# A change to a kernel

A Trainium2 kernel in Tile for eight cores. Each change is traced through the code before it is run; then its result is given, and at the end why.

## The inputs

From the reference program:

~~~python
kernel_name = 'mk_xattn_ffn_d2_seqx_r2_599342'
~~~

The reference program's inputs, by name, type and shape, before any split over the cores:

~~~text
x: bfloat16 [8, 100, 512]
ctx_1024: bfloat16 [8, 722, 512]
L0_xattn_w_q: bfloat16 [512, 512]
L0_xattn_w_k: bfloat16 [512, 512]
L0_xattn_w_v: bfloat16 [512, 512]
L0_xattn_w_o: bfloat16 [512, 512]
L0_ffn_gate_w: bfloat16 [8, 512]
L0_ffn_balance_bias: bfloat16 [8]
L0_ffn_w1: bfloat16 [8, 1024, 512]
L0_ffn_w2: bfloat16 [8, 512, 1024]
L1_xattn_Wq: bfloat16 [512, 512]
L1_xattn_bq: bfloat16 [512]
L1_xattn_Wk: bfloat16 [512, 512]
L1_xattn_bk: bfloat16 [512]
L1_xattn_Wv: bfloat16 [512, 512]
L1_xattn_bv: bfloat16 [512]
L1_xattn_Wo: bfloat16 [512, 512]
L1_xattn_bo: bfloat16 [512]
L1_ffn_Wg: bfloat16 [8, 512]
L1_ffn_ln_scale: bfloat16 [8, 512]
L1_ffn_ln_bias: bfloat16 [8, 512]
L1_ffn_W1: bfloat16 [8, 512, 128]
L1_ffn_b1: bfloat16 [8, 128]
L1_ffn_W2: bfloat16 [8, 128, 512]
L1_ffn_b2: bfloat16 [8, 512]
~~~

## The kernel

This version passes the check below.

~~~python
from concourse import mybir, bass
from concourse.masks import make_identity
BF = mybir.dt.bfloat16
F32 = mybir.dt.float32
U32 = mybir.dt.uint32
AF = mybir.ActivationFunctionType
OP = mybir.AluOpType
AX = mybir.AxisListType
ET = mybir.EngineType
CORES = ("core_a", "core_b", "hbm")
T = 100
D = 512
NK = 722
NKP = 768
KL = NK - 640
HK = 361
NH = 16
E = 8
GROUPS = [list(range(8))]
SCALE = 1.0 / (32.0 ** 0.5)
SHIFT = 32.0
SUM_LO, SUM_HI = 1e-28, 1e34
def input_shard_spec():
    return {
        "x": (CORES, None, None),
        "ctx_1024": (CORES, None, None),
        "L0_ffn_w1": (CORES, None, None),
        "L0_ffn_w2": (CORES, None, None),
    }
def kernel(tc, ins, outs):
    nc = tc.nc
    with tc.sbuf_pool(name="sb", bufs=1) as sb, \
         tc.sbuf_pool(name="rot", bufs=2) as rot, \
         tc.psum_pool(name="ps", bufs=1) as ps, \
         tc.manual_schedule(engines={ET.PE, ET.Activation, ET.DVE, ET.Pool}):
        body(tc, nc, ins, outs, sb, rot, ps)
def body(tc, nc, ins, outs, sb, rot, ps):
    def one(shape=(128, 512), dt=F32):
        return ps.tile(list(shape), dt, name="one", tag="one", bufs=3)
    def two():
        return ps.tile([128, 2, 512], F32, name="two", tag="two", bufs=2)
    turn_no = [0]
    def flat():
        turn_no[0] += 1
        return two()[:, 0, :] if turn_no[0] % 5 in (2, 4) else one()[:]
    def load_t(src, rows, name):
        t = sb.tile([128, src.shape[-1] // 128, rows], BF, name=name)
        nc.sync.dma_start_transpose(out=t[:], in_=src)
        return t
    ctx = ins["ctx_1024"]
    CA = 368
    ctxT = sb.tile([128, 4, NKP], BF, name="ctxT")
    nc.sync.dma_start_transpose(out=ctxT[:, :, 0:CA], in_=ctx[0, 0:CA, :])
    wk0 = [load_t(ins["L0_xattn_w_k"][0:256, :], 256, "wk0a")]
    xb = sb.tile([T, D], BF, name="xb")
    nc.scalar.dma_start(out=xb[:], in_=ins["x"][0])
    ct2 = sb.tile([2, D], BF, name="ct2")
    nc.scalar.dma_start(out=ct2[:], in_=ctx[0, 720:722, :])
    nc.sync.dma_start_transpose(out=ctxT[:, :, CA:720], in_=ctx[0, CA:720, :])
    wq0 = [load_t(ins["L0_xattn_w_q"][0:256, :], 256, "wq0a")]
    wk0.append(load_t(ins["L0_xattn_w_k"][256:512, :], 256, "wk0b"))
    wq0.append(load_t(ins["L0_xattn_w_q"][256:512, :], 256, "wq0b"))
    wv0 = load_t(ins["L0_xattn_w_v"][:, :], 512, "wv0")
    wo0 = load_t(ins["L0_xattn_w_o"][:, :], 512, "wo0")
    wv1 = load_t(ins["L1_xattn_Wv"][:, :], 512, "wv1")
    w1T = load_t(ins["L0_ffn_w1"][0], 1024, "w1T")
    w2T = load_t(ins["L0_ffn_w2"][0], 512, "w2T")
    wk1 = load_t(ins["L1_xattn_Wk"][:, :], 512, "wk1")
    wq1 = load_t(ins["L1_xattn_Wq"][:, :], 512, "wq1")
    wo1 = load_t(ins["L1_xattn_Wo"][:, :], 512, "wo1")
    W1f = sb.tile([128, E, 4, 128], BF, name="W1f")
    W2f = sb.tile([128, E, D], BF, name="W2f")
    nc.scalar.preload_act_table_set("natural_log_exp_and_others")
    ident = sb.tile([128, 128], BF, name="ident")
    make_identity(nc, ident[:])
    ones = sb.tile([128, 512], BF, name="ones")
    nc.vector.memset(ones[:], 1.0)
    nc.vector.memset(ctxT[:, :, NK:NKP], 0.0)
    pts = [sb.tile([128, 12, 128], BF, name=f"pt{i}") for i in range(6)]
    for t in pts:
        nc.vector.memset(t[:, :, T:128], 0.0)
    small = sb.tile([32, D], BF, name="small")
    for i, nm in enumerate(("L0_ffn_gate_w", "L1_ffn_Wg", "L1_ffn_ln_scale", "L1_ffn_ln_bias")):
        nc.gpsimd.dma_start(out=small[8 * i:8 * i + 8, :], in_=ins[nm][:, :])
    small2 = sb.tile([20, 128], BF, name="small2")
    for i, nm in enumerate(("L1_xattn_bq", "L1_xattn_bk", "L1_xattn_bv")):
        nc.gpsimd.dma_start(out=small2[4 * i:4 * i + 4, :], in_=ins[nm][:].rearrange("(a b) -> a b", b=128))
    nc.gpsimd.dma_start(out=small2[12:20, :], in_=ins["L1_ffn_b1"][:, :])
    k0, k1 = [sb.tile([128, 4, NKP], BF, name=n) for n in ("k0", "k1")]
    v0, v1 = [sb.tile([128, 6, NH, 33], BF, name=n) for n in ("v0", "v1")]
    for k in (k0, k1):
        nc.gpsimd.memset(k[:, :, NK:NKP], 0.0)
    for v in (v0, v1):
        nc.gpsimd.memset(v[:, :, :, 32:33], 1.0)
    bo_all = sb.tile([T, D], BF, name="bo_all")
    nc.gpsimd.dma_start(out=bo_all[:], in_=ins["L1_xattn_bo"][:].rearrange("(a b) -> a b", a=1).to_broadcast([T, D]))
    b2 = sb.tile([8, D], BF, name="b2")
    nc.gpsimd.dma_start(out=b2[:], in_=ins["L1_ffn_b2"][:, :])
    bal = sb.tile([1, E], BF, name="bal")
    nc.gpsimd.dma_start(out=bal[:], in_=ins["L0_ffn_balance_bias"][:].rearrange("(a b) -> a b", a=1))
    iota8 = sb.tile([T, E], F32, name="iota8")
    nc.gpsimd.iota(iota8[:], pattern=[[1, E]], base=0, channel_multiplier=0, allow_small_or_imprecise_dtypes=True)
    def warm(n):
        p = one()
        for i in range(n):
            nc.tensor.matmul(p[:], lhsT=ones[:, 0:128], rhs=ones[:], start=True, stop=True)
    def ln_stats(stats):
        mv = rot.tile([T, 2], F32, name="bnmv")
        nc.vector.bn_aggr(mv[:], stats[:].rearrange("p a b -> p (a b)"))
        lv = rot.tile([T, 1], F32, name="bnlv")
        nc.scalar.activation(lv[:], mv[:, 1:2], AF.Ln, bias=1e-5)
        rstd = rot.tile([T, 1], F32, name="rstd")
        nc.scalar.activation(rstd[:], lv[:], AF.Exp, scale=-0.5)
        return mv, rstd
    def ln_apply(src, mv, rstd, xh):
        nc.vector.tensor_scalar(xh[:], src, mv[:, 0:1], rstd[:], op0=OP.subtract, op1=OP.mult)
    def transpose_x(xh, xT, strided=False):
        p = one([128, 4, T], BF)
        for k in range(4):
            s = xh[:, bass.ds(k, 128, step=4)] if strided else xh[:, k * 128:(k + 1) * 128]
            nc.tensor.transpose(p[:, k, :], s, ident[0:T, 0:T])
        nc.vector.tensor_copy(xT[:], p[:])
    def q_piece(q, xT, w, wo, o, n, bias):
        p = one([128, n, T])
        for i in range(n):
            for k in range(4):
                nc.tensor.matmul(p[:, i, :], lhsT=w[:, k, wo + 128 * i:wo + 128 * i + 128], rhs=xT[:, k, :],
                                 start=(k == 0), stop=(k == 3))
        if bias is None:
            nc.vector.tensor_copy(q[:, o:o + n, :], p[:])
        else:
            nc.vector.tensor_tensor(q[:, o:o + n, :], p[:], bias[:, o:o + n].unsqueeze(2).to_broadcast([128, n, T]),
                                    op=OP.add)
    def k_mm(c, w, wo):
        p = one()
        for k in range(4):
            nc.tensor.matmul(p[:, 0:HK], lhsT=w[:, k, wo:wo + 128], rhs=ctxT[:, k, HK * c:HK * c + HK],
                             start=(k == 0), stop=(k == 3))
        return p
    def k_ev(kT, o, c, p, bias, eng):
        dst = kT[:, o, HK * c:HK * c + HK]
        if bias is None:
            nc.vector.tensor_copy(dst, p[:, 0:HK])
        elif eng == "act":
            nc.scalar.activation(dst, p[:, 0:HK], AF.Identity, bias=bias[:, o:o + 1])
        else:
            nc.vector.tensor_scalar(dst, p[:, 0:HK], bias[:, o:o + 1], None, op0=OP.add)
    def k_piece(kT, o, w, wo, bias, eng):
        for c in range(2):
            k_ev(kT, o, c, k_mm(c, w, wo), bias, eng)
    def v_mm(i, w, p=None, ks=range(4)):
        if p is None:
            p = one()
        for k in ks:
            nc.tensor.matmul(p[:], lhsT=ctxT[:, k, 128 * i:128 * i + 128], rhs=w[:, k, :], start=(k == 0),
                             stop=(k == 3))
        return p
    def v_ev(v, i, p, eng):
        dst = v[:, i, :, 0:32]
        src = p[:].rearrange("p (h d) -> p h d", d=32)
        if eng == "act":
            nc.scalar.copy(dst, src)
        else:
            nc.vector.tensor_copy(dst, src)
    class Attn:
        def __init__(self, l, qT, kT, v, w, resid, vbias, strided):
            self.l, self.qT, self.kT, self.v, self.w = l, qT, kT, v, w
            self.resid, self.vbias, self.strided = resid, vbias, strided
            self.oT = sb.tile([128, 4, T], BF, name="oT" + l)
            self.at = sb.tile([T, NH, 32], BF, name="at" + l)
            self.rec = sb.tile([T, NH], F32, name="rec" + l)
            self.xo = sb.tile([T, D], F32, name="xo" + l)
            self.xh = sb.tile([T, D], BF, name="xh" + l)
            self.xT = sb.tile([128, 4, T], BF, name="xT" + l)
        def scores(self, p, split=()):
            g, jj = p // 2, 2 * (p % 2)
            pt = pts[p % 6]
            banks, tiles = {}, {}
            for j in range(2):
                if j in split:
                    banks[j] = [one(), one()]
                else:
                    tiles[j] = two()
                    banks[j] = [tiles[j][:, c, :] for c in range(2)]
            for i in range(6):
                for j in range(2):
                    rows = slice(32 * (jj + j), 32 * (jj + j) + 32)
                    c, s = divmod(i, 3)
                    nc.tensor.matmul(banks[j][c][:, s * T:(s + 1) * T], lhsT=self.kT[rows, g, 128 * i:128 * i + 128],
                                     rhs=self.qT[rows, g, :], start=True, stop=True)
            for j in range(2):
                if j in split:
                    for c in range(2):
                        nc.scalar.activation(pt[:, 6 * j + 3 * c:6 * j + 3 * c + 3, 0:T],
                                             banks[j][c][:, 0:3 * T].rearrange("p (s t) -> p s t", s=3), AF.Exp,
                                             bias=-SHIFT, scale=SCALE)
                else:
                    nc.scalar.activation(pt[:, 6 * j:6 * j + 6, 0:T].rearrange("p (c s) t -> p c s t", c=2),
                                         tiles[j][:, :, 0:3 * T].rearrange("p c (s t) -> p c s t", s=3), AF.Exp,
                                         bias=-SHIFT, scale=SCALE)
        SEG = ((0, 8), (8, 12), (12, 16))
        def values(self, p):
            if p == 6:
                self.acc = one([128, 4, 33])
            elif p in (0, 4):
                self.acc = ps.tile([128, 8, 33], F32, name="acc", tag="acc", bufs=1)
            base = {0: 0, 1: 0, 2: 8, 3: 12}[p // 2] if p >= 4 else 0
            for j in range(2):
                h = 2 * p + j
                for i in range(6):
                    r = KL if i == 5 else 128
                    nc.tensor.matmul(self.acc[:, h - base, :], lhsT=pts[p % 6][0:r, 6 * j + i, :],
                                     rhs=self.v[0:r, i, h, :], start=(i == 0), stop=(i == 5))
        def normalize(self, seg):
            a, b = self.SEG[seg]
            o = self.acc
            nc.vector.reciprocal(self.rec[:, a:b], o[0:T, 0:b - a, 32])
            nc.vector.tensor_tensor(self.at[:, a:b, :], o[0:T, 0:b - a, 0:32],
                                    self.rec[:, a:b].unsqueeze(2).to_broadcast([T, b - a, 32]), op=OP.mult)
        def turn(self, g, n):
            p = one([128, n, T], BF)
            flat = self.at[:].rearrange("t h d -> t (h d)")
            for i in range(n):
                nc.tensor.transpose(p[:, i, :], flat[:, (g + i) * 128:(g + i + 1) * 128], ident[0:T, 0:T])
            dst = self.oT[:, g:g + n, :]
            if self.vbias is None:
                nc.vector.tensor_copy(dst, p[:])
            else:
                nc.vector.tensor_tensor(dst, p[:], self.vbias[:, g:g + n].unsqueeze(2).to_broadcast([128, n, T]),
                                        op=OP.add)
        def count(self):
            junk = rot.tile([T, NH], F32, name="junk")
            cnt = rot.tile([T, 2], F32, name="cnt")
            nc.vector.tensor_scalar(junk[:], self.rec[:], 1.0 / SUM_HI, 0.0, op0=OP.is_lt, op1=OP.add,
                                    accum_out=cnt[:, 0:1])
            nc.vector.tensor_scalar(junk[:], self.rec[:], 1.0 / SUM_LO, 0.0, op0=OP.is_gt, op1=OP.add,
                                    accum_out=cnt[:, 1:2])
            self.cb = rot.tile([T, 2], BF, name="cntb")
            nc.vector.tensor_copy(self.cb[:], cnt[:])
        def flag(self):
            p = one()
            for c in range(2):
                nc.tensor.matmul(p[0:1, 0:1], lhsT=ones[0:T, 0:1], rhs=self.cb[:, c:c + 1], start=(c == 0),
                                 stop=(c == 1))
            fl = sb.tile([1, 1], mybir.dt.int32, name="flag" + self.l)
            nc.vector.tensor_copy(fl[:], p[0:1, 0:1])
            return fl
        def o_start(self):
            self.ph = [two(), two()]
            for half in range(2):
                for n, r in enumerate(self.resid):
                    nc.tensor.matmul(self.ph[half][0:T, 0, 0:256], lhsT=ident[0:T, 0:T],
                                     rhs=r[:, 256 * half:256 * half + 256], start=(n == 0), stop=False)
        def o_part(self, g, half):
            cols = slice(256 * half, 256 * half + 256)
            nc.tensor.matmul(self.ph[half][0:T, 0, 0:256], lhsT=self.oT[:, g, :], rhs=self.w[:, g, cols],
                             start=False, stop=(g == 3))
        def o_first(self):
            self.o_start()
            for half in range(2):
                for g in range(2):
                    self.o_part(g, half)
        def o_second(self, gs=(2, 3)):
            self.stats = rot.tile([T, 2, 6], F32, name="bnst")
            for half in range(2):
                cols = slice(256 * half, 256 * half + 256)
                for g in gs:
                    self.o_part(g, half)
                p = self.ph[half][0:T, 0, 0:256]
                nc.vector.bn_stats(self.stats[:, half, :], p)
                nc.scalar.copy(self.xo[:, cols], p)
        def norm_a(self):
            self.mv, self.rstd = ln_stats(self.stats)
        def norm_b(self):
            ln_apply(self.xo[:], self.mv, self.rstd, self.xh)
        def norm_c(self):
            transpose_x(self.xh, self.xT, self.strided)
        def true_max(self):
            flat = self.at[:].rearrange("t h d -> t (h d)")
            with tc.For_i(0, 4) as g:
                gs = bass.ds(g, 1)
                qg = rot.tile([128, T], BF, name="qg_fb", bufs=1)
                kg = rot.tile([128, NK], BF, name="kg_fb", bufs=1)
                vg = rot.tile([128, 6, 4, 33], BF, name="vg_fb", bufs=1)
                ag = rot.tile([T, 128], BF, name="ag_fb", bufs=1)
                nc.vector.tensor_copy(qg[:], self.qT[:, gs, :].rearrange("p a t -> p (a t)"))
                nc.vector.tensor_copy(kg[:], self.kT[:, gs, 0:NK].rearrange("p a t -> p (a t)"))
                nc.vector.tensor_copy(vg[:], self.v[:, :, bass.ds(4 * g, 4), :])
                for j in range(4):
                    rows = slice(32 * j, 32 * j + 32)
                    p = two()
                    for c in range(2):
                        nc.tensor.matmul(p[0:T, c, 0:HK], lhsT=qg[rows, :], rhs=kg[rows, HK * c:HK * c + HK],
                                         start=True, stop=True)
                    nm = rot.tile([T, 1], F32, name="nm_fb")
                    nc.vector.tensor_reduce(out=nm[:], in_=p[0:T, :, 0:HK], axis=AX.XY, op=OP.max, negate=True)
                    nc.vector.tensor_scalar(nm[:], nm[:], SCALE, None, op0=OP.mult)
                    pr = rot.tile([T, NK], BF, name="pr_fb", bufs=1)
                    sm = rot.tile([T, 1], F32, name="sm_fb")
                    nc.scalar.activation(pr[:].rearrange("p (c t) -> p c t", c=2), p[0:T, :, 0:HK], AF.Exp,
                                         bias=nm[:], scale=SCALE, accum_out=sm[:])
                    nc.vector.reciprocal(sm[:], sm[:])
                    pT = one([128, 6, T], BF)
                    for i in range(6):
                        r = KL if i == 5 else 128
                        nc.tensor.transpose(pT[0:r, i, :], pr[:, 128 * i:128 * i + r], ident[0:T, 0:T])
                    pTs = rot.tile([128, 6, T], BF, name="pTs_fb", bufs=1)
                    nc.vector.tensor_copy(pTs[:, 0:5, :], pT[:, 0:5, :])
                    nc.vector.tensor_copy(pTs[0:KL, 5, :], pT[0:KL, 5, :])
                    o = one()
                    for i in range(6):
                        r = KL if i == 5 else 128
                        nc.tensor.matmul(o[0:T, 0:32], lhsT=pTs[0:r, i, :], rhs=vg[0:r, i, j, 0:32],
                                         start=(i == 0), stop=(i == 5))
                    nc.vector.tensor_scalar(ag[:, rows], o[0:T, 0:32], sm[:], None, op0=OP.mult)
                nc.vector.tensor_copy(flat[:, bass.ds(128 * g, 128)], ag[:])
            self.turn(0, 2)
            self.turn(2, 2)
            self.o_first()
            self.o_second()
            self.norm_a()
            self.norm_b()
        def fallback(self, fl):
            bad = nc.values_load(fl[0:1, 0:1], min_val=0, max_val=1 << 20, skip_runtime_bounds_check_because="count")
            with tc.If(bad != 0):
                self.true_max()
    warm(9)
    q0 = sb.tile([128, 4, T], BF, name="q0")
    xha = sb.tile([T, D], BF, name="xha")
    xTa = sb.tile([128, 4, T], BF, name="xTa")
    sta = rot.tile([T, 2, 6], F32, name="bnst")
    for c in range(2):
        nc.vector.bn_stats(sta[:, c, :], xb[:, 256 * c:256 * c + 256])
    mva, rsa = ln_stats(sta)
    ln_apply(xb[:], mva, rsa, xha)
    pk = [k_mm(0, wk0[0], 0), k_mm(0, wk0[0], 128)]
    pct = one([128, 4, 2], BF)
    for k in range(4):
        nc.tensor.transpose(pct[:, k, :], ct2[:, k * 128:(k + 1) * 128], ident[0:2, 0:2])
    nc.vector.tensor_copy(ctxT[:, :, 720:722], pct[:])
    k_ev(k0, 0, 0, pk[0], None, "dve")
    transpose_x(xha, xTa)
    k_ev(k0, 1, 0, pk[1], None, "dve")
    k_ev(k0, 0, 1, k_mm(1, wk0[0], 0), None, "dve")
    q_piece(q0, xTa, wq0[0], 0, 0, 2, None)
    k_ev(k0, 1, 1, k_mm(1, wk0[0], 128), None, "dve")
    a0 = Attn("0", q0, k0, v0, wo0, [xb], None, False)
    a0.scores(0)
    k_piece(k0, 2, wk0[1], 0, None, "dve")
    a0.scores(1)
    q_piece(q0, xTa, wq0[1], 0, 2, 2, None)
    k_ev(k0, 3, 0, k_mm(0, wk0[1], 128), None, "dve")
    a0.scores(2)
    k_ev(k0, 3, 1, k_mm(1, wk0[1], 128), None, "dve")
    v_ev(v0, 0, v_mm(0, wv0), "dve")
    a0.scores(3)
    for i in (1, 2):
        v_ev(v0, i, v_mm(i, wv0), "dve")
    a0.scores(4)
    for i in (3, 4):
        v_ev(v0, i, v_mm(i, wv0), "dve")
    a0.scores(5)
    v_ev(v0, 5, v_mm(5, wv0), "dve")
    p = one([128, 4, 32], BF)
    for k in range(4):
        nc.tensor.transpose(p[:, k, :], small[:, k * 128:(k + 1) * 128], ident[0:32, 0:32])
    smT = sb.tile([128, 4, 32], BF, name="smT")
    nc.scalar.copy(smT[:], p[:])
    p = one([128, 4, 32], BF)
    for k in range(4):
        nc.tensor.transpose(p[:, k, :], small[:, bass.ds(k, 128, step=4)], ident[0:32, 0:32])
    smTs = sb.tile([128, 4, 32], BF, name="smTs")
    nc.scalar.copy(smTs[:], p[:])
    p = one([128, 32], BF)
    nc.tensor.transpose(p[:, 0:20], small2[:], ident[0:20, 0:20])
    s2T = sb.tile([128, 20], F32, name="s2T")
    nc.scalar.copy(s2T[:], p[:, 0:20])
    a0.values(0)
    a0.values(1)
    a0.scores(6)
    a0.values(2)
    a0.values(3)
    a0.normalize(0)
    v_ev(v1, 0, v_mm(0, wv1), "dve")
    a0.scores(7)
    a0.values(4)
    a0.values(5)
    a0.turn(0, 2)
    a0.normalize(1)
    a0.values(6)
    a0.o_first()
    a0.values(7)
    a0.normalize(2)
    a0.turn(2, 1)
    for half in range(2):
        a0.o_part(2, half)
    a0.turn(3, 1)
    a0.count()
    pv = v_mm(1, wv1, None, (0, 1))
    a0.o_second((3,))
    v_mm(1, wv1, pv, (2, 3))
    a0.norm_a()
    v_ev(v1, 1, pv, "act")
    fl0 = a0.flag()
    a0.norm_b()
    v_ev(v1, 2, v_mm(2, wv1), "act")
    a0.fallback(fl0)
    a0.norm_c()
    x1, xT1 = a0.xo, a0.xT
    xall = sb.tile([128, E, 4 * T], BF, name="xall")
    with tc.collective(replica_groups=GROUPS, shared_outs=[xall[:]], sems=1) as cc:
        (recv,) = cc.sems
        inc = cc.remote_dma_broadcast_einops(xall[:], xT1[:].rearrange("p k t -> p (k t)"), remote_sem=recv,
                                             repeat="R p f -> S p R f")
        cc.wait_inc(recv, inc, acquire=[xall[:]])
    lg0 = sb.tile([T, E], F32, name="lg0")
    p = one()
    for k in range(4):
        nc.tensor.matmul(p[0:T, 0:E], lhsT=xT1[:, k, :], rhs=smT[:, k, 0:8], start=(k == 0), stop=False)
    nc.tensor.matmul(p[0:T, 0:E], lhsT=ones[0:1, 0:T], rhs=bal[:], start=False, stop=True)
    nc.vector.tensor_copy(lg0[:], p[0:T, 0:E])
    m8 = sb.tile([T, 8], F32, name="m8")
    i8 = sb.tile([T, 8], U32, name="i8")
    nc.vector.max_with_indices(m8[:], i8[:], lg0[:])
    ex = sb.tile([T, 2], F32, name="ex")
    nc.scalar.activation(ex[:], m8[:, 0:2], AF.Exp, scale=-1.0)
    i8f = sb.tile([T, 8], F32, name="i8f")
    nc.vector.tensor_copy(i8f[:], i8[:])
    sg = sb.tile([T, 2], F32, name="sg")
    nc.vector.tensor_scalar(sg[:], ex[:], 1.0, None, op0=OP.add)
    nc.vector.reciprocal(sg[:], sg[:])
    den = sb.tile([T, 1], F32, name="den")
    nc.vector.tensor_scalar(den[:], sg[:, 0:1], sg[:, 1:2], 1e-6, op0=OP.add, op1=OP.add)
    nc.vector.reciprocal(den[:], den[:])
    nc.vector.tensor_scalar(sg[:], sg[:], den[:], None, op0=OP.mult)
    c0 = sb.tile([T, E], F32, name="c0")
    c1 = sb.tile([T, E], F32, name="c1")
    nc.vector.tensor_scalar(c0[:], iota8[:], i8f[:, 0:1], sg[:, 0:1], op0=OP.is_equal, op1=OP.mult)
    nc.vector.tensor_scalar(c1[:], iota8[:], i8f[:, 1:2], sg[:, 1:2], op0=OP.is_equal, op1=OP.mult)
    combb = sb.tile([T, E], BF, name="combb")
    nc.vector.tensor_tensor(combb[:], c0[:], c1[:], op=OP.add)
    for i in (3, 4, 5):
        v_ev(v1, i, v_mm(i, wv1), "act")
    def spread(src, dst_of):
        for c in range(2):
            p = one()
            for e in range(4 * c, 4 * c + 4):
                nc.tensor.matmul(p[:, (e % 4) * T:(e % 4 + 1) * T], lhsT=src[:, e:e + 1].to_broadcast([T, 128]),
                                 rhs=ident[0:T, 0:T], start=True, stop=True)
            dst_of(c, p[:, 0:4 * T].rearrange("p (e t) -> p e t", t=T))
    xav = xall[:].rearrange("p r (k t) -> p r k t", k=4)
    hT = sb.tile([128, 8, 800], BF, name="hT")
    def h_piece(m):
        for c in range(2):
            p = flat()
            for k in range(4):
                nc.tensor.matmul(p[:, 0:400], lhsT=w1T[:, k, m * 128:(m + 1) * 128],
                                 rhs=xav[:, 4 * c:4 * c + 4, k, :], start=(k == 0), stop=(k == 3))
            nc.scalar.activation(hT[:, m, 400 * c:400 * c + 400], p[:, 0:400], AF.Silu)
    h_piece(0)
    nc.scalar.dma_start(out=W1f[:], in_=ins["L1_ffn_W1"].rearrange("e (p k) h -> p e k h", k=4))
    h_piece(1)
    cb = sb.tile([128, E, T], BF, name="cb")
    spread(combb, lambda c, p: nc.vector.tensor_copy(cb[:, 4 * c:4 * c + 4, :], p))
    cball = sb.tile([128, E, T], BF, name="cball")
    with tc.collective(replica_groups=GROUPS, shared_outs=[cball[:]], sems=1) as cc:
        (recv,) = cc.sems
        inc = cc.remote_dma_broadcast_einops(cball[:], cb[:], remote_sem=recv, rearrange="R p S t -> S p R t")
        cc.wait_inc(recv, inc, acquire=[cball[:]])
    W1s = sb.tile([128, E, 4, 128], BF, name="W1s")
    lnsb = sb.tile([128, E, 4], BF, name="lnsb")
    nc.gpsimd.tensor_copy(lnsb[:], smTs[:, :, 16:24].rearrange("p k e -> p e k"))
    for e in range(E):
        nc.gpsimd.tensor_tensor(W1s[:, e], W1f[:, e], lnsb[:, e, :].unsqueeze(2).to_broadcast([128, 4, 128]),
                                op=OP.mult)
    for m in range(2, 8):
        h_piece(m)
        if m == 4:
            nc.scalar.dma_start(out=W2f[:], in_=ins["L1_ffn_W2"].rearrange("e h d -> h e d"))
    nc.scalar.preload_act_table_set("natural_log_exp_and_others")
    def split(src, l):
        hi = sb.tile([T, D], BF, name="hi" + l)
        lo = sb.tile([T, D], BF, name="lo" + l)
        nc.vector.tensor_copy(hi[:], src[:])
        nc.vector.tensor_tensor(lo[:], src[:], hi[:], op=OP.subtract)
        return [hi, lo]
    x1s = split(x1, "1")
    x2 = sb.tile([T, D], F32, name="x2")
    st2 = rot.tile([T, 4, 6], F32, name="bnst2")
    def y_piece(dt, yT, slot):
        for c in range(2):
            p = flat()
            for m in range(8):
                nc.tensor.matmul(p[:, 0:400], lhsT=w2T[:, m, dt * 128:(dt + 1) * 128],
                                 rhs=hT[:, m, 400 * c:400 * c + 400], start=(m == 0), stop=(m == 7))
            nc.vector.tensor_tensor(yT[:, 4 * c:4 * c + 4, slot, :],
                                    p[:, 0:400].rearrange("p (s t) -> p s t", t=T),
                                    cball[:, 4 * c:4 * c + 4, :], op=OP.mult)
    def send_back(yT, yall):
        with tc.collective(replica_groups=GROUPS, shared_outs=[yall[:]], sems=1) as cc:
            (recv,) = cc.sems
            inc = cc.remote_dma_broadcast_einops(yall[:].rearrange("p r k t -> p r (k t)"),
                                                 yT[:].rearrange("p r k t -> p r (k t)"), remote_sem=recv,
                                                 rearrange="R p S f -> S p R f")
            cc.wait_inc(recv, inc, acquire=[yall[:]])
    def combine(yall, dts):
        p = one()
        cols = slice(dts[0] * 128, (dts[-1] + 1) * 128)
        n = 128 * len(dts)
        for i, r in enumerate(x1s):
            nc.tensor.matmul(p[0:T, 0:n], lhsT=ident[0:T, 0:T], rhs=r[:, cols], start=(i == 0), stop=False)
        for s, dt in enumerate(dts):
            for e in range(E):
                nc.tensor.matmul(p[0:T, s * 128:(s + 1) * 128], lhsT=yall[:, e, s, :], rhs=ident[:],
                                 start=False, stop=(e == E - 1 and dt == dts[-1]))
        for s, dt in enumerate(dts):
            nc.vector.bn_stats(st2[:, dt, :], p[0:T, s * 128:(s + 1) * 128])
        nc.scalar.copy(x2[:, cols], p[0:T, 0:n])
    parts = ((0, 1, 2), (3,))
    yTs = [sb.tile([128, E, len(d), T], BF, name=f"yT{i}") for i, d in enumerate(parts)]
    yalls = [sb.tile([128, E, len(d), T], BF, name=f"yall{i}") for i, d in enumerate(parts)]
    for s, dt in enumerate(parts[0]):
        y_piece(dt, yTs[0], s)
    send_back(yTs[0], yalls[0])
    y_piece(3, yTs[1], 0)
    send_back(yTs[1], yalls[1])
    kb = s2T[:, 4:8]
    def k1_half(o, c, eng):
        k_ev(k1, o, c, k_mm(c, wk1, 128 * o), kb, eng)
    def hidden_bias(es):
        for e in es:
            for k in range(4):
                nc.tensor.matmul(phb[:, e:e + 1], lhsT=W1f[:, e, k, :], rhs=smTs[:, k, 24 + e:25 + e],
                                 start=(k == 0), stop=(k == 3))
    combine(yalls[0], parts[0])
    k1_half(0, 0, "dve")
    combine(yalls[1], parts[1])
    xhb = sb.tile([T, D], BF, name="xhb")
    xTb = sb.tile([128, 4, T], BF, name="xTb")
    mvb, rsb = ln_stats(st2)
    k1_half(0, 1, "act")
    ln_apply(x2[:], mvb, rsb, xhb)
    k1_half(1, 0, "act")
    transpose_x(xhb, xTb)
    phb = one()
    hidden_bias(range(4))
    q1 = sb.tile([128, 4, T], BF, name="q1")
    q_piece(q1, xTb, wq1, 0, 0, 2, s2T[:, 0:4])
    hidden_bias(range(4, 8))
    hbT = sb.tile([128, E], BF, name="hbT")
    nc.vector.tensor_tensor(hbT[:], phb[:, 0:E], s2T[:, 12:20], op=OP.add)
    bvf = s2T[:, 8:12]
    a1 = Attn("1", q1, k1, v1, wo1, None, bvf, True)
    a1.scores(0)
    q_piece(q1, xTb, wq1, 256, 2, 2, s2T[:, 0:4])
    a1.scores(1, (0,))
    k1_half(1, 1, "dve")
    a1.scores(2, (1,))
    nc.vector.tensor_tensor(a1.xo[:], x2[:], bo_all[:], op=OP.add)
    a1.resid = split(a1.xo, "2")
    a1.values(0)
    k1_half(2, 0, "dve")
    a1.scores(3)
    a1.values(1)
    k1_half(2, 1, "dve")
    a1.scores(4, (0,))
    a1.values(2)
    k1_half(3, 0, "dve")
    a1.scores(5, (1,))
    a1.values(3)
    k1_half(3, 1, "dve")
    a1.normalize(0)
    a1.scores(6)
    p = one([128, 128], BF)
    nc.tensor.transpose(p[0:E, :], hbT[:], ident[:])
    hb = sb.tile([E, 128], BF, name="hb")
    nc.vector.tensor_copy(hb[:], p[0:E, :])
    oneh = sb.tile([E, E, T], BF, name="oneh")
    nc.vector.tensor_copy(oneh[:], ident[0:E, 0:E].unsqueeze(2).to_broadcast([E, E, T]))
    a1.values(4)
    a1.turn(0, 2)
    a1.scores(7, (0,))
    a1.values(5)
    a1.normalize(1)
    a1.o_first()
    a1.values(6)
    a1.turn(2, 1)
    a1.values(7)
    a1.normalize(2)
    for half in range(2):
        a1.o_part(2, half)
    warm(2)
    a1.turn(3, 1)
    a1.count()
    warm(1)
    a1.o_second((3,))
    fl1 = a1.flag()
    a1.norm_a()
    a1.norm_b()
    warm(7)
    a1.fallback(fl1)
    a1.norm_c()
    x3, xT3 = a1.xo, a1.xT
    gl = sb.tile([128, E, T], BF, name="gl")
    gm = sb.tile([128, E, T], BF, name="gm")
    phs = [one(), one()]
    for c in range(2):
        nc.tensor.matmul(phs[c][:, 0:400], lhsT=hb[:], rhs=oneh[:, 4 * c:4 * c + 4, :], start=True, stop=False)
    p = one()
    for k in range(4):
        nc.tensor.matmul(p[0:T, 0:E], lhsT=xT3[:, k, :], rhs=smTs[:, k, 8:16], start=(k == 0), stop=(k == 3))
    lg1 = sb.tile([T, E], F32, name="lg1")
    nc.vector.tensor_copy(lg1[:], p[0:T, 0:E])
    n8 = sb.tile([T, 8], F32, name="n8")
    j8 = sb.tile([T, 8], U32, name="j8")
    nc.vector.max_with_indices(n8[:], j8[:], lg1[:])
    sel = sb.tile([T, E], BF, name="sel")
    nc.vector.tensor_scalar(sel[:], iota8[:], j8[:, 0:1], None, op0=OP.is_equal)
    def hidden(c):
        p = phs[c]
        for e in range(4 * c, 4 * c + 4):
            for k in range(4):
                nc.tensor.matmul(p[:, (e % 4) * T:(e % 4 + 1) * T], lhsT=W1s[:, e, k, :], rhs=xT3[:, k, :],
                                 start=False, stop=(k == 3 and e == 4 * c + 3))
        nc.scalar.activation(gl[:, 4 * c:4 * c + 4, :].rearrange("p e t -> p (e t)"), p[:, 0:400], AF.Gelu)
    hidden(0)
    pst = two()[:].rearrange("p a b -> p (a b)").bitcast(BF)
    nc.tensor.transpose(pst[0:E, 0:T], sel[:], ident[0:T, 0:T])
    selT = sb.tile([E, T], BF, name="selT")
    nc.vector.tensor_copy(selT[:], pst[0:E, 0:T])
    pms = []
    for c in range(2):
        p = one() if c == 0 else ps.tile([128, 512], F32, name="acc", tag="acc", bufs=1)
        for e in range(4 * c, 4 * c + 4):
            nc.tensor.matmul(p[:, (e % 4) * T:(e % 4 + 1) * T], lhsT=sel[:, e:e + 1].to_broadcast([T, 128]),
                             rhs=ident[0:T, 0:T], start=True, stop=True)
        pms.append(p[:, 0:4 * T].rearrange("p (e t) -> p e t", t=T))
    hidden(1)
    for c in range(2):
        cs = slice(4 * c, 4 * c + 4)
        nc.vector.tensor_tensor(gm[:, cs, :], pms[c], gl[:, cs, :], op=OP.mult)
    HD = D // 2
    po = [two()[:, 0, :], two()[:, 0, :]]
    for half in range(2):
        nc.tensor.matmul(po[half][0:T, 0:HD], lhsT=selT[:], rhs=b2[:, half * HD:(half + 1) * HD], start=True,
                         stop=False)
    for half in range(2):
        for c in range(2):
            for e in range(4 * c, 4 * c + 4):
                nc.tensor.matmul(po[half][0:T, 0:HD], lhsT=gm[:, e, :], rhs=W2f[:, e, half * HD:(half + 1) * HD],
                                 start=False, stop=(e == E - 1))
    x4 = [sb.tile([T, HD], BF, name=f"x4{half}") for half in range(2)]
    oall = [sb.tile([128, E, HD], BF, name=f"oall{half}") for half in range(2)]
    with tc.collective(replica_groups=GROUPS, shared_outs=[o[0:T] for o in oall], sems=2) as cc:
        incs = []
        for half in range(2):
            nc.vector.tensor_tensor(x4[half][:], po[half][0:T, 0:HD], x3[:, half * HD:(half + 1) * HD], op=OP.add)
            incs.append(cc.remote_dma_broadcast_einops(oall[half][0:T], x4[half][:], remote_sem=cc.sems[half],
                                                       repeat="R p f -> S p R f"))
        for half in range(2):
            cc.wait_inc(cc.sems[half], incs[half], acquire=[oall[half][0:T]])
    for half, eng in enumerate((nc.sync, nc.scalar)):
        cols = slice(half * HD, (half + 1) * HD)
        eng.dma_start(out=outs[0][:, :, cols].rearrange("r p f -> p r f"), in_=oall[half][0:T])
~~~

## The check

Each version is built for the chip and then run in the instruction-level simulator with its race detector on. The run must end, and the outputs must be finite and agree with the reference within bounds. A version can fail by a data race, a semaphore race, a deadlock, NaN or inf, wrong values, a read of memory that it has not written, or a refusal by the build. The simulator fills memory that was never written with NaN and refuses most reads of bytes that still belong to an earlier tile. Tile gives a tile its slot at its first write; tiles of one tag take their slots in the order in which the code first writes them, while other ready work may be reordered; a deadlock over slots is found when the kernel is built.

## Change 1, to the kernel above

~~~diff
--- before.py
+++ after.py
@@ -71,6 +71,8 @@
     W1f = sb.tile([128, E, 4, 128], BF, name="W1f")
     W2f = sb.tile([128, E, D], BF, name="W2f")
     nc.scalar.preload_act_table_set("natural_log_exp_and_others")
+    mhalf = sb.tile([128, 1], F32, name="mhalf")
+    nc.gpsimd.memset(mhalf[:], -0.5)
     ident = sb.tile([128, 128], BF, name="ident")
     make_identity(nc, ident[:])
     ones = sb.tile([128, 512], BF, name="ones")
@@ -104,21 +106,33 @@
         p = one()
         for i in range(n):
             nc.tensor.matmul(p[:], lhsT=ones[:, 0:128], rhs=ones[:], start=True, stop=True)
-    def ln_stats(stats):
-        mv = rot.tile([T, 2], F32, name="bnmv")
+    def ln_stats(stats, mv=None, rstd=None):
+        if mv is None:
+            mv = rot.tile([T, 2], F32, name="bnmv")
+            rstd = rot.tile([T, 1], F32, name="rstd")
         nc.vector.bn_aggr(mv[:], stats[:].rearrange("p a b -> p (a b)"))
-        lv = rot.tile([T, 1], F32, name="bnlv")
-        nc.scalar.activation(lv[:], mv[:, 1:2], AF.Ln, bias=1e-5)
-        rstd = rot.tile([T, 1], F32, name="rstd")
-        nc.scalar.activation(rstd[:], lv[:], AF.Exp, scale=-0.5)
+        ve = rot.tile([T, 1], F32, name="bnve")
+        nc.vector.tensor_scalar(ve[:], mv[:, 1:2], 1e-5, None, op0=OP.add)
+        nc.gpsimd.tensor_tensor(rstd[:], ve[:], mhalf[0:T, :], op=OP.pow)
         return mv, rstd
-    def ln_apply(src, mv, rstd, xh):
-        nc.vector.tensor_scalar(xh[:], src, mv[:, 0:1], rstd[:], op0=OP.subtract, op1=OP.mult)
+    def ln_apply(src, mv, rstd, xh, parts=2):
+        n = D // parts
+        for c in range(parts):
+            cols = slice(n * c, n * c + n)
+            nc.vector.tensor_scalar(xh[:, cols], src[:, cols], mv[:, 0:1], rstd[:], op0=OP.subtract, op1=OP.mult)
+    def transpose_half(xh, xT, c):
+        p = one([128, 2, T], BF)
+        for k in range(2):
+            nc.tensor.transpose(p[:, k, :], xh[:, (2 * c + k) * 128:(2 * c + k + 1) * 128], ident[0:T, 0:T])
+        nc.vector.tensor_copy(xT[:, 2 * c:2 * c + 2, :], p[:])
     def transpose_x(xh, xT, strided=False):
+        if not strided:
+            for c in range(2):
+                transpose_half(xh, xT, c)
+            return
         p = one([128, 4, T], BF)
         for k in range(4):
-            s = xh[:, bass.ds(k, 128, step=4)] if strided else xh[:, k * 128:(k + 1) * 128]
-            nc.tensor.transpose(p[:, k, :], s, ident[0:T, 0:T])
+            nc.tensor.transpose(p[:, k, :], xh[:, bass.ds(k, 128, step=4)], ident[0:T, 0:T])
         nc.vector.tensor_copy(xT[:], p[:])
     def q_piece(q, xT, w, wo, o, n, bias):
         p = one([128, n, T])
@@ -131,9 +145,10 @@
         else:
             nc.vector.tensor_tensor(q[:, o:o + n, :], p[:], bias[:, o:o + n].unsqueeze(2).to_broadcast([128, n, T]),
                                     op=OP.add)
-    def k_mm(c, w, wo):
-        p = one()
-        for k in range(4):
+    def k_mm(c, w, wo, p=None, ks=range(4)):
+        if p is None:
+            p = one()
+        for k in ks:
             nc.tensor.matmul(p[:, 0:HK], lhsT=w[:, k, wo:wo + 128], rhs=ctxT[:, k, HK * c:HK * c + HK],
                              start=(k == 0), stop=(k == 3))
         return p
@@ -166,9 +181,12 @@
         def __init__(self, l, qT, kT, v, w, resid, vbias, strided):
             self.l, self.qT, self.kT, self.v, self.w = l, qT, kT, v, w
             self.resid, self.vbias, self.strided = resid, vbias, strided
-            self.oT = sb.tile([128, 4, T], BF, name="oT" + l)
+            self.oT = sb.tile([128, 4, 128], BF, name="oT" + l)
+            nc.gpsimd.memset(self.oT[:, :, T:128], 0.0)
             self.at = sb.tile([T, NH, 32], BF, name="at" + l)
             self.rec = sb.tile([T, NH], F32, name="rec" + l)
+            self.mv = sb.tile([T, 2], F32, name="mv" + l)
+            self.rstd = sb.tile([T, 1], F32, name="rstd" + l)
             self.xo = sb.tile([T, D], F32, name="xo" + l)
             self.xh = sb.tile([T, D], BF, name="xh" + l)
             self.xT = sb.tile([128, 4, T], BF, name="xT" + l)
@@ -222,43 +240,36 @@
             flat = self.at[:].rearrange("t h d -> t (h d)")
             for i in range(n):
                 nc.tensor.transpose(p[:, i, :], flat[:, (g + i) * 128:(g + i + 1) * 128], ident[0:T, 0:T])
-            dst = self.oT[:, g:g + n, :]
+            dst = self.oT[:, g:g + n, 0:T]
             if self.vbias is None:
                 nc.vector.tensor_copy(dst, p[:])
             else:
                 nc.vector.tensor_tensor(dst, p[:], self.vbias[:, g:g + n].unsqueeze(2).to_broadcast([128, n, T]),
                                         op=OP.add)
         def count(self):
-            junk = rot.tile([T, NH], F32, name="junk")
-            cnt = rot.tile([T, 2], F32, name="cnt")
-            nc.vector.tensor_scalar(junk[:], self.rec[:], 1.0 / SUM_HI, 0.0, op0=OP.is_lt, op1=OP.add,
-                                    accum_out=cnt[:, 0:1])
-            nc.vector.tensor_scalar(junk[:], self.rec[:], 1.0 / SUM_LO, 0.0, op0=OP.is_gt, op1=OP.add,
-                                    accum_out=cnt[:, 1:2])
-            self.cb = rot.tile([T, 2], BF, name="cntb")
-            nc.vector.tensor_copy(self.cb[:], cnt[:])
+            self.cb = rot.tile([T, 2, NH], BF, name="cntb")
+            nc.gpsimd.tensor_scalar(self.cb[:, 0, :], self.rec[:], 1.0 / SUM_HI, None, op0=OP.is_lt)
+            nc.gpsimd.tensor_scalar(self.cb[:, 1, :], self.rec[:], 1.0 / SUM_LO, None, op0=OP.is_gt)
         def flag(self):
             p = one()
-            for c in range(2):
-                nc.tensor.matmul(p[0:1, 0:1], lhsT=ones[0:T, 0:1], rhs=self.cb[:, c:c + 1], start=(c == 0),
-                                 stop=(c == 1))
+            nc.tensor.matmul(p[0:1, 0:2 * NH], lhsT=ones[0:T, 0:1], rhs=self.cb[:].rearrange("t a h -> t (a h)"),
+                             start=True, stop=True)
             fl = sb.tile([1, 1], mybir.dt.int32, name="flag" + self.l)
-            nc.vector.tensor_copy(fl[:], p[0:1, 0:1])
+            nc.vector.tensor_reduce(out=fl[:], in_=p[0:1, 0:2 * NH], axis=AX.X, op=OP.max)
             return fl
         def o_start(self):
             self.ph = [two(), two()]
             for half in range(2):
                 for n, r in enumerate(self.resid):
-                    nc.tensor.matmul(self.ph[half][0:T, 0, 0:256], lhsT=ident[0:T, 0:T],
+                    nc.tensor.matmul(self.ph[half][:, 0, 0:256], lhsT=ident[0:T, :],
                                      rhs=r[:, 256 * half:256 * half + 256], start=(n == 0), stop=False)
         def o_part(self, g, half):
             cols = slice(256 * half, 256 * half + 256)
-            nc.tensor.matmul(self.ph[half][0:T, 0, 0:256], lhsT=self.oT[:, g, :], rhs=self.w[:, g, cols],
+            nc.tensor.matmul(self.ph[half][:, 0, 0:256], lhsT=self.oT[:, g, :], rhs=self.w[:, g, cols],
                              start=False, stop=(g == 3))
-        def o_first(self):
-            self.o_start()
-            for half in range(2):
-                for g in range(2):
+        def o_parts(self, gs):
+            for g in gs:
+                for half in range(2):
                     self.o_part(g, half)
         def o_second(self, gs=(2, 3)):
             self.stats = rot.tile([T, 2, 6], F32, name="bnst")
@@ -270,9 +281,9 @@
                 nc.vector.bn_stats(self.stats[:, half, :], p)
                 nc.scalar.copy(self.xo[:, cols], p)
         def norm_a(self):
-            self.mv, self.rstd = ln_stats(self.stats)
+            ln_stats(self.stats, self.mv, self.rstd)
         def norm_b(self):
-            ln_apply(self.xo[:], self.mv, self.rstd, self.xh)
+            ln_apply(self.xo[:], self.mv, self.rstd, self.xh, 1 if self.strided else 2)
         def norm_c(self):
             transpose_x(self.xh, self.xT, self.strided)
         def true_max(self):
@@ -316,10 +327,10 @@
                 nc.vector.tensor_copy(flat[:, bass.ds(128 * g, 128)], ag[:])
             self.turn(0, 2)
             self.turn(2, 2)
-            self.o_first()
+            self.o_start()
+            self.o_parts((0, 1))
             self.o_second()
             self.norm_a()
-            self.norm_b()
         def fallback(self, fl):
             bad = nc.values_load(fl[0:1, 0:1], min_val=0, max_val=1 << 20, skip_runtime_bounds_check_because="count")
             with tc.If(bad != 0):
@@ -388,23 +399,21 @@
     a0.turn(0, 2)
     a0.normalize(1)
     a0.values(6)
-    a0.o_first()
     a0.values(7)
     a0.normalize(2)
+    a0.count()
     a0.turn(2, 1)
-    for half in range(2):
-        a0.o_part(2, half)
+    a0.o_start()
+    a0.o_parts((0,))
     a0.turn(3, 1)
-    a0.count()
-    pv = v_mm(1, wv1, None, (0, 1))
+    a0.o_parts((1, 2))
     a0.o_second((3,))
-    v_mm(1, wv1, pv, (2, 3))
+    fl0 = a0.flag()
+    v_ev(v1, 1, v_mm(1, wv1), "act")
     a0.norm_a()
-    v_ev(v1, 1, pv, "act")
-    fl0 = a0.flag()
+    a0.fallback(fl0)
     a0.norm_b()
     v_ev(v1, 2, v_mm(2, wv1), "act")
-    a0.fallback(fl0)
     a0.norm_c()
     x1, xT1 = a0.xo, a0.xT
     xall = sb.tile([128, E, 4 * T], BF, name="xall")
@@ -441,13 +450,13 @@
     nc.vector.tensor_tensor(combb[:], c0[:], c1[:], op=OP.add)
     for i in (3, 4, 5):
         v_ev(v1, i, v_mm(i, wv1), "act")
-    def spread(src, dst_of):
-        for c in range(2):
-            p = one()
-            for e in range(4 * c, 4 * c + 4):
-                nc.tensor.matmul(p[:, (e % 4) * T:(e % 4 + 1) * T], lhsT=src[:, e:e + 1].to_broadcast([T, 128]),
-                                 rhs=ident[0:T, 0:T], start=True, stop=True)
-            dst_of(c, p[:, 0:4 * T].rearrange("p (e t) -> p e t", t=T))
+    def spread(src, c, p):
+        for e in range(4 * c, 4 * c + 4):
+            nc.tensor.matmul(p[:, (e % 4) * T:(e % 4 + 1) * T], lhsT=src[:, e:e + 1].to_broadcast([T, 128]),
+                             rhs=ident[0:T, 0:T], start=True, stop=True)
+        return p[:, 0:4 * T].rearrange("p (e t) -> p e t", t=T)
+    def acc_bank():
+        return ps.tile([128, 512], F32, name="acc", tag="acc", bufs=1)
     xav = xall[:].rearrange("p r (k t) -> p r k t", k=4)
     hT = sb.tile([128, 8, 800], BF, name="hT")
     def h_piece(m):
@@ -459,9 +468,11 @@
             nc.scalar.activation(hT[:, m, 400 * c:400 * c + 400], p[:, 0:400], AF.Silu)
     h_piece(0)
     nc.scalar.dma_start(out=W1f[:], in_=ins["L1_ffn_W1"].rearrange("e (p k) h -> p e k h", k=4))
-    h_piece(1)
     cb = sb.tile([128, E, T], BF, name="cb")
-    spread(combb, lambda c, p: nc.vector.tensor_copy(cb[:, 4 * c:4 * c + 4, :], p))
+    for c in range(2):
+        nc.vector.tensor_copy(cb[:, 4 * c:4 * c + 4, :], spread(combb, c, acc_bank()))
+        if c == 0:
+            h_piece(1)
     cball = sb.tile([128, E, T], BF, name="cball")
     with tc.collective(replica_groups=GROUPS, shared_outs=[cball[:]], sems=1) as cc:
         (recv,) = cc.sems
@@ -478,11 +489,11 @@
         if m == 4:
             nc.scalar.dma_start(out=W2f[:], in_=ins["L1_ffn_W2"].rearrange("e h d -> h e d"))
     nc.scalar.preload_act_table_set("natural_log_exp_and_others")
-    def split(src, l):
+    def split(src, l, eng=nc.vector):
         hi = sb.tile([T, D], BF, name="hi" + l)
         lo = sb.tile([T, D], BF, name="lo" + l)
-        nc.vector.tensor_copy(hi[:], src[:])
-        nc.vector.tensor_tensor(lo[:], src[:], hi[:], op=OP.subtract)
+        eng.tensor_copy(hi[:], src[:])
+        eng.tensor_tensor(lo[:], src[:], hi[:], op=OP.subtract)
         return [hi, lo]
     x1s = split(x1, "1")
     x2 = sb.tile([T, D], F32, name="x2")
@@ -533,7 +544,7 @@
                 nc.tensor.matmul(phb[:, e:e + 1], lhsT=W1f[:, e, k, :], rhs=smTs[:, k, 24 + e:25 + e],
                                  start=(k == 0), stop=(k == 3))
     combine(yalls[0], parts[0])
-    k1_half(0, 0, "dve")
+    k1_half(0, 0, "act")
     combine(yalls[1], parts[1])
     xhb = sb.tile([T, D], BF, name="xhb")
     xTb = sb.tile([128, 4, T], BF, name="xTb")
@@ -541,64 +552,63 @@
     k1_half(0, 1, "act")
     ln_apply(x2[:], mvb, rsb, xhb)
     k1_half(1, 0, "act")
-    transpose_x(xhb, xTb)
-    phb = one()
-    hidden_bias(range(4))
+    transpose_half(xhb, xTb, 0)
+    transpose_half(xhb, xTb, 1)
+    pk = k_mm(1, wk1, 128, None, (0, 1))
     q1 = sb.tile([128, 4, T], BF, name="q1")
     q_piece(q1, xTb, wq1, 0, 0, 2, s2T[:, 0:4])
-    hidden_bias(range(4, 8))
-    hbT = sb.tile([128, E], BF, name="hbT")
-    nc.vector.tensor_tensor(hbT[:], phb[:, 0:E], s2T[:, 12:20], op=OP.add)
+    k_ev(k1, 1, 1, k_mm(1, wk1, 128, pk, (2, 3)), kb, "dve")
     bvf = s2T[:, 8:12]
     a1 = Attn("1", q1, k1, v1, wo1, None, bvf, True)
     a1.scores(0)
     q_piece(q1, xTb, wq1, 256, 2, 2, s2T[:, 0:4])
     a1.scores(1, (0,))
-    k1_half(1, 1, "dve")
+    k1_half(2, 0, "dve")
     a1.scores(2, (1,))
-    nc.vector.tensor_tensor(a1.xo[:], x2[:], bo_all[:], op=OP.add)
-    a1.resid = split(a1.xo, "2")
+    nc.gpsimd.tensor_tensor(a1.xo[:], x2[:], bo_all[:], op=OP.add)
+    a1.resid = split(a1.xo, "2", nc.gpsimd)
     a1.values(0)
-    k1_half(2, 0, "dve")
+    k1_half(2, 1, "dve")
     a1.scores(3)
     a1.values(1)
-    k1_half(2, 1, "dve")
+    k1_half(3, 0, "dve")
     a1.scores(4, (0,))
     a1.values(2)
-    k1_half(3, 0, "dve")
+    k1_half(3, 1, "dve")
     a1.scores(5, (1,))
     a1.values(3)
-    k1_half(3, 1, "dve")
     a1.normalize(0)
     a1.scores(6)
-    p = one([128, 128], BF)
-    nc.tensor.transpose(p[0:E, :], hbT[:], ident[:])
-    hb = sb.tile([E, 128], BF, name="hb")
-    nc.vector.tensor_copy(hb[:], p[0:E, :])
+    phb = one()
+    hidden_bias(range(8))
+    hbT = sb.tile([128, E], BF, name="hbT")
+    nc.vector.tensor_tensor(hbT[:], phb[:, 0:E], s2T[:, 12:20], op=OP.add)
     oneh = sb.tile([E, E, T], BF, name="oneh")
-    nc.vector.tensor_copy(oneh[:], ident[0:E, 0:E].unsqueeze(2).to_broadcast([E, E, T]))
+    nc.gpsimd.tensor_copy(oneh[:], ident[0:E, 0:E].unsqueeze(2).to_broadcast([E, E, T]))
     a1.values(4)
     a1.turn(0, 2)
     a1.scores(7, (0,))
     a1.values(5)
     a1.normalize(1)
-    a1.o_first()
+    p = one([128, 128], BF)
+    nc.tensor.transpose(p[0:E, :], hbT[:], ident[:])
+    hb = sb.tile([E, 128], BF, name="hb")
+    nc.vector.tensor_copy(hb[:], p[0:E, :])
     a1.values(6)
-    a1.turn(2, 1)
     a1.values(7)
     a1.normalize(2)
-    for half in range(2):
-        a1.o_part(2, half)
-    warm(2)
+    a1.count()
+    a1.turn(2, 1)
+    a1.o_start()
+    a1.o_parts((0,))
     a1.turn(3, 1)
-    a1.count()
-    warm(1)
+    a1.o_parts((1, 2))
     a1.o_second((3,))
     fl1 = a1.flag()
     a1.norm_a()
+    a1.fallback(fl1)
     a1.norm_b()
-    warm(7)
-    a1.fallback(fl1)
+    warm(4)
     a1.norm_c()
     x3, xT3 = a1.xo, a1.xT
     gl = sb.tile([128, E, T], BF, name="gl")
@@ -624,31 +634,25 @@
                                  start=False, stop=(k == 3 and e == 4 * c + 3))
         nc.scalar.activation(gl[:, 4 * c:4 * c + 4, :].rearrange("p e t -> p (e t)"), p[:, 0:400], AF.Gelu)
     hidden(0)
+    hidden(1)
+    pms = [spread(sel, 0, one()[:]), spread(sel, 1, acc_bank()[:])]
     pst = two()[:].rearrange("p a b -> p (a b)").bitcast(BF)
     nc.tensor.transpose(pst[0:E, 0:T], sel[:], ident[0:T, 0:T])
     selT = sb.tile([E, T], BF, name="selT")
-    nc.vector.tensor_copy(selT[:], pst[0:E, 0:T])
-    pms = []
-    for c in range(2):
-        p = one() if c == 0 else ps.tile([128, 512], F32, name="acc", tag="acc", bufs=1)
-        for e in range(4 * c, 4 * c + 4):
-            nc.tensor.matmul(p[:, (e % 4) * T:(e % 4 + 1) * T], lhsT=sel[:, e:e + 1].to_broadcast([T, 128]),
-                             rhs=ident[0:T, 0:T], start=True, stop=True)
-        pms.append(p[:, 0:4 * T].rearrange("p (e t) -> p e t", t=T))
-    hidden(1)
     for c in range(2):
         cs = slice(4 * c, 4 * c + 4)
         nc.vector.tensor_tensor(gm[:, cs, :], pms[c], gl[:, cs, :], op=OP.mult)
+        if c == 0:
+            nc.vector.tensor_copy(selT[:], pst[0:E, 0:T])
     HD = D // 2
     po = [two()[:, 0, :], two()[:, 0, :]]
     for half in range(2):
         nc.tensor.matmul(po[half][0:T, 0:HD], lhsT=selT[:], rhs=b2[:, half * HD:(half + 1) * HD], start=True,
                          stop=False)
-    for half in range(2):
-        for c in range(2):
-            for e in range(4 * c, 4 * c + 4):
-                nc.tensor.matmul(po[half][0:T, 0:HD], lhsT=gm[:, e, :], rhs=W2f[:, e, half * HD:(half + 1) * HD],
-                                 start=False, stop=(e == E - 1))
+    for c, half in ((0, 0), (0, 1), (1, 0), (1, 1)):
+        for e in range(4 * c, 4 * c + 4):
+            nc.tensor.matmul(po[half][0:T, 0:HD], lhsT=gm[:, e, :], rhs=W2f[:, e, half * HD:(half + 1) * HD],
+                             start=False, stop=(e == E - 1))
     x4 = [sb.tile([T, HD], BF, name=f"x4{half}") for half in range(2)]
     oall = [sb.tile([128, E, HD], BF, name=f"oall{half}") for half in range(2)]
     with tc.collective(replica_groups=GROUPS, shared_outs=[o[0:T] for o in oall], sems=2) as cc:
~~~

### Trace

1. The hunks in order.
- `mhalf` is a [128,1] F32 SBUF tile filled by Pool.
- `ln_stats` replaces Ln and Exp by an add on DVE and a `pow` on Pool. It takes optional `mv` and `rstd`.
- `ln_apply` runs in column parts; `transpose_half` uses tag `one`; the unstrided `transpose_x` makes two tiles instead of one.
- `k_mm` takes `p` and `ks`.
- `oT` grows to 128 columns with a zeroed tail; `mv` and `rstd` become `sb` tiles.
- `count` goes to Pool, and `flag` reduces 32 columns by max. The `o_*` matmuls write 128 rows, and `o_parts` replaces `o_first`.
- `true_max` loses `norm_b`; in both layers `fallback` now stands before `norm_b`.
- `spread` takes a bank. `cb` and the second `pms` use tag `acc`.
- `split` takes an engine. The k1 pieces, `phb` and `hb` move.
- The tail runs `hidden(1)` earlier, moves `pst` and the `selT` copy, and reorders the output matmuls.

2. `nc.gpsimd.tensor_tensor(rstd[:], ve[:], mhalf[0:T, :], op=OP.pow)`: are the operands legal and written? All three are F32 SBUF tiles of [100,1], so Pool touches no PSUM. `mhalf` is filled before any call, and `ve` is written by DVE one line earlier. The value is (var+1e-5)^-0.5, the same as exp(-0.5·ln(var+1e-5)). The Trainium skill does not list Pool's ALU ops, so the legality of `pow` there stays a small open risk.

3. Prologue slots of `one` (three). `pk` takes A and B, and `pct` takes C. DVE order is: copy of `pct`, `k_ev` of `pk[0]`, copy of half 0, copy of half 1, `k_ev` of `pk[1]`. Two tiles are now asked for before `pk[1]` is read. Can half 1 be forced onto B? Then its copy would wait for the transposes, those for B's release, and that for a later instruction on DVE: a cycle. Slots, however, come from a free pool when first written. C is free after the `pct` copy and A after `k_ev(k0, 0, 0, pk[0], ...)`, and both precede the half copies. The two halves take C and A while B stays live. Under strict rotation this would lock; under a free pool it does not.

4. `transpose_half` indices: c=0 reads `xh` columns 0:128 and 128:256; c=1 reads 256:384 and 384:512. They go to `xT` 0:2 and 2:4, which matches the former four. Each transpose writes 100 bf16 elements at byte 0 or 200 of the tile, both word-aligned and even in length, as the Trainium skill's PSUM page requires for 2-byte transposes.

5. `ln_apply`: `src` is always an AP (`xb[:]`, `self.xo[:]`, `x2[:]`), so `src[:, cols]` works. With parts=2 the columns are 0:256 and 256:512; with parts=1, 0:512. All of `xh` is written.

6. Wider output projection. `lhsT=ident[0:T, :]` is K=100, M=128; columns 100..127 of those rows are zero, so rows 100..127 of the bank receive 0. `oT[:, :, T:128]` is zeroed in the constructor and `turn` writes only 0:T. Is any unwritten byte read by `lhsT=self.oT[:, g, :]`? Columns 0..99 come from `turn` and 100..127 from the memset, so none. Each half has its own bank and opens with `start=(n == 0)`.

7. Trips of layer 0: `turn(0,2)` fills g=0,1 and `turn(2,1)` fills g=2. Then `o_start` and `o_parts((0,))`, then `turn(3,1)`, `o_parts((1, 2))` and `o_second((3,))`. Groups 0,1,2,3 are each added once per half, with stop at g=3. The two `two` slots are those of `scores(7)`, already read by Exp before `values(7)`. Layer 1 has the same sequence, with `hi` and `lo` as residuals. In layer 1 `scores(7, (0,))` holds one `two` and two `one` tiles, likewise consumed before.

8. `count` and `flag`. `rec` is complete after `normalize(2)`, and `count` follows it. Pool writes 0/1 in bf16 to both [T,16] planes. The matmul `p[0:1, 0:2 * NH]` gives 32 counts of at most 100, and the max is nonzero exactly when some entry is bad. The int32 output is SBUF and the input is PSUM on DVE. A maximum accumulates nothing, so low precision does not arise. Every column of `cb` is written.

9. `fallback` before `norm_b`. Does the branch leave a different tile behind in Python? `o_second` inside the branch rebinds `self.stats`, but `norm_a` writes the fixed `self.mv` and `self.rstd`; `xo` is fixed too. `norm_b` after the branch reads those, correct whether the branch runs or not. No `one` or `two` tile is live across it: `flag`'s bank is read by the reduce, `ph` by `o_second`, and v1 piece 1 by ScalarE.

10. `cb`: `acc_bank()` is one bank, tag `acc`, bufs=1. Its last holder is `values(4)` of layer 0, read by `normalize(1)`. The first spread is copied by DVE, `h_piece(1)` runs, and the second spread waits for that copy. DVE waits on nothing later. Both halves of `cb` are written before its broadcast.

11. k1 coverage. The writes are (0,0),(0,1),(1,0), then (1,1) through `pk`, then (2,0) after `scores(1)`, (2,1) after `values(0)`, (3,0) and (3,1). `scores(2)` needs g=1, `scores(4)` needs g=2 and `scores(6)` needs g=3; each is finished before its reader. `pk` uses ks (0,1) then (2,3), start only at 0 and stop only at 3; the `q_piece` between them has another bank, so its start does not clear `pk`'s bits. `k1_half(0, 0, "act")` takes the F32 bias `kb`, ready since layer 0.

12. Pool work in layer 1: `a1.xo` comes from `x2` and `bo_all`, then `hi` and `lo`, all SBUF. They precede `o_start`, and `o_second` overwrites `xo` only after the matmuls that read `hi` and `lo`. The chain DVE `ve` → Pool `rstd` → DVE `ln_apply` has no backward edge. `oneh` and W1s are written before `phs` and `hidden`. Pool instructions that share rows keep the same partition per core, and Tile places the waits.

13. `phb`: `hidden_bias` is called only after `phb = one()`. Each column's four matmuls finish before the next start, so clearing bits loses nothing. `hbT`, the transpose and `hb` come before `phs` reads `hb`.

14. Tail: `phs` holds two `one` slots and the gate the third, freed by the copy to `lg1`. `pms[0]` takes a free one and `pms[1]` takes `acc`, freed at `normalize(1)`. `pst` takes one `two`, `po[0]` the other, and `po[1]` waits for `selT`'s copy. DVE order is gm half 0, `selT`, gm half 1. Half 0 needs `hidden(0)` and spread 0, both earlier on PE. No cycle closes. The output loop covers e=0..7 for each half, with stop at e=7.

15. No fault is met. The riskiest new access is half 1 in the prologue, closed by `nc.vector.tensor_copy(ctxT[:, :, 720:722], pct[:])`, which frees a slot early under free-pool allocation. The leftover doubts are that allocation order and the Pool `pow`. The forecast is a pass.

Verdict before the run: it passes the check (chance of passing: 80 in 100).

### Result

The version passed the check.

## Why change 1 passed

A near version read memory that it had not written, or went out of bounds:

~~~text
concourse.bass_interp.WorkerFailure: Worker process crashed during simulation: 1 (exit code 1), 2 (exit code 1), 3 (exit code 1), 4 (exit code 1), 5 (exit code 1), 6 (exit code 1), 7 (exit code 1), 8 (exit code 1)
Worker 1 raised RuntimeError: Attempt to read data for sbuf tensor bnmv_804 (id: 85) accessed memory that's potentially conflicting with
- bnmv_203 (line 110, id: 46)
(The other workers' errors are in this exception's `raised`, and on stderr.)
~~~

From that version to this one:

~~~diff
--- before.py
+++ after.py
@@ -107,8 +107,9 @@
         for i in range(n):
             nc.tensor.matmul(p[:], lhsT=ones[:, 0:128], rhs=ones[:], start=True, stop=True)
-    def ln_stats(stats):
-        mv = rot.tile([T, 2], F32, name="bnmv")
+    def ln_stats(stats, mv=None, rstd=None):
+        if mv is None:
+            mv = rot.tile([T, 2], F32, name="bnmv")
+            rstd = rot.tile([T, 1], F32, name="rstd")
         nc.vector.bn_aggr(mv[:], stats[:].rearrange("p a b -> p (a b)"))
-        rstd = rot.tile([T, 1], F32, name="rstd")
         ve = rot.tile([T, 1], F32, name="bnve")
         nc.vector.tensor_scalar(ve[:], mv[:, 1:2], 1e-5, None, op0=OP.add)
@@ -185,4 +186,6 @@
             self.at = sb.tile([T, NH, 32], BF, name="at" + l)
             self.rec = sb.tile([T, NH], F32, name="rec" + l)
+            self.mv = sb.tile([T, 2], F32, name="mv" + l)
+            self.rstd = sb.tile([T, 1], F32, name="rstd" + l)
             self.xo = sb.tile([T, D], F32, name="xo" + l)
             self.xh = sb.tile([T, D], BF, name="xh" + l)
@@ -279,5 +282,5 @@
                 nc.scalar.copy(self.xo[:, cols], p)
         def norm_a(self):
-            self.mv, self.rstd = ln_stats(self.stats)
+            ln_stats(self.stats, self.mv, self.rstd)
         def norm_b(self):
             ln_apply(self.xo[:], self.mv, self.rstd, self.xh, 1 if self.strided else 2)
@@ -329,5 +332,4 @@
             self.o_second()
             self.norm_a()
-            self.norm_b()
         def fallback(self, fl):
             bad = nc.values_load(fl[0:1, 0:1], min_val=0, max_val=1 << 20, skip_runtime_bounds_check_because="count")
~~~

The easiest place to break is the value that crosses `with tc.If(bad != 0):`. Python traces `true_max` whether or not the arm is taken at run time, and `norm_b` now reads `self.mv` and `self.rstd` after the arm. That the arm was skipped here is likely; the message does not say.

In the near version `self.mv, self.rstd = ln_stats(self.stats)` took fresh `rot` tiles. The arm's call rebound both names to tiles written only inside the arm. With the arm skipped, the following `ln_apply` reads a tile nothing wrote, whose slot still holds an earlier one. The message names this: a read of `bnmv_804` conflicting with `bnmv_203`. That 804 is the arm's tile and 203 an earlier one of the same tag is likely; `rstd` was exposed in the same way.

The passing version prevents it with `ln_stats(self.stats, self.mv, self.rstd)` on tiles the constructor makes once. The outer call fills them on every path and the arm only overwrites them. `xo` is fixed likewise, and the outer code does not read `self.stats` or `self.ph` after the arm.

The original kernel also rebound the names, but its outer `norm_b` came before `fallback`, so before the arm could rebind them; the arm had its own `norm_b` right after its `norm_a`, and the later `norm_c` read the fixed `self.xh`. The rule comes from the code and the message.

The trace in hindsight. The forecast was right, and step 9 decided it: it asked whether the branch leaves another tile behind and closed on the fixed `self.mv` and `self.rstd`. The closing step instead ranked prologue half 1 as riskiest; the near run shows the arm was the place that broke.

Steps 2 and 3 rested partly on a guess, about `pow` on Pool and about the choice of slot. The result settles that the build accepts both and that the prologue does not lock; it settles nothing about the chip. That a taken arm gives right values is not shown by either result.

To carry over. When a read moves past a conditional block, list every Python name the arm rebinds to a new tile, and check that what is read afterwards is one fixed tile written on the path that skips the arm.
